# A change to a kernel

A Trainium2 kernel in raw Bass. Each change is traced through the code before it is run; then its result is given, and at the end why.

## The inputs

From the reference program:

~~~python
kernel_name = 'mk_gnn_preln_d4_gnn_r32_7e534f'
~~~

The reference program's inputs, by name, type and shape:

~~~text
x: float32 [3125, 128]
src: int32 [50000]
dst: int32 [50000]
edge_attr_32: float32 [50000, 32]
edge_attr_64: float32 [50000, 64]
edge_type_5: int32 [50000]
node_type_3: int32 [3125]
L0_gnn_We: float32 [3, 64, 128]
L0_gnn_be: float32 [3, 128]
L0_gnn_W1: float32 [3, 128, 128]
L0_gnn_b1: float32 [3, 128]
L0_gnn_W2: float32 [3, 128, 128]
L0_gnn_b2: float32 [3, 128]
L0_gnn_gamma: float32 [3, 128]
L0_gnn_beta: float32 [3, 128]
L1_gnn_WQ: float32 [5, 128, 128]
L1_gnn_WK: float32 [5, 128, 128]
L1_gnn_WV: float32 [5, 128, 128]
L1_gnn_a_vec: float32 [256]
L2_gnn_W_Q: float32 [3, 8, 16, 16]
L2_gnn_W_K: float32 [3, 8, 16, 16]
L2_gnn_W_V: float32 [3, 8, 16, 16]
L2_gnn_W_edge: float32 [5, 8, 16, 16]
L2_gnn_mu: float32 [8, 5]
L2_gnn_W_out: float32 [128, 128]
L2_gnn_b_out: float32 [128]
L2_gnn_ln1_g: float32 [128]
L2_gnn_ln1_b: float32 [128]
L2_gnn_W1: float32 [128, 512]
L2_gnn_b1: float32 [512]
L2_gnn_W2: float32 [512, 128]
L2_gnn_b2: float32 [128]
L2_gnn_ln2_g: float32 [128]
L2_gnn_ln2_b: float32 [128]
L3_gnn_W1: float32 [128, 288]
L3_gnn_b1: float32 [128]
L3_gnn_W2: float32 [128, 128]
L3_gnn_b2: float32 [128]
L3_gnn_Wu: float32 [128, 128]
L3_gnn_bu: float32 [128]
L3_gnn_gamma: float32 [128]
L3_gnn_beta: float32 [128]
~~~

## The kernel

This version passes the check below. Parts that the changes do not touch are left out, as marked.

~~~python
from contextlib import ExitStack
import numpy as np
import concourse.bass as bass
from concourse import mybir
F32 = mybir.dt.float32
I32 = mybir.dt.int32
ALU = mybir.AluOpType
ACT = mybir.ActivationFunctionType
DVE, PE = mybir.EngineType.DVE, mybir.EngineType.PE
AX = mybir.AxisListType.X
P = 128
N, E, D = 3125, 50000, 128
NBLK = (N + P - 1) // P
NPAD = NBLK * P
LASTROWS = N - (NBLK - 1) * P
EA, EB = 64, 32
NREL, NTYPE, NHEAD = 5, 3, 8
HD = D // NHEAD
FF = 4 * D
EP, EC = 125, 400
B = 4
NT = -(-((E + NBLK * (P - 1)) // P) // (2 * B)) * 2 * B
NB = NT // B
REC = EA + EB + 4
SC = 8
FILL = 13
G = 400
NG = NPAD // G
T1W = D + 4
EAB = EA + EB
W2N = D + NHEAD
LN_EPS = 1e-5
BIG = 1e30
def build(nc, a, out):
    ctx = ExitStack()
    with ctx:
        def sb(name, shape, dt=F32):
            return ctx.enter_context(nc.sbuf_tensor(name, shape, dt))
        def sem(name):
            return ctx.enter_context(nc.semaphore(name))
        def dram(name, shape, dt=F32):
            return nc.dram_tensor(name, shape, dt, kind="Internal").ap()
        rec = dram("slot_records", [NT * P, REC])
        eat = dram("edge_attr_T", [NB, EAB, B * P])
        tab0 = dram("table_gine", [NPAD, D])
        tab1 = dram("table_rel", [NPAD * NREL, T1W])
        tab2k = dram("table_keys", [NPAD * NREL, D])
        tab2v = dram("table_values", [NPAD, D])
        tab3 = dram("table_msg", [NPAD, D])
        ident = sb("ident", [P, P])
        iota_n = sb("iota_n", [P, P])
# ... lines 52 to 57 left out
        nb = sb("nb", [P, NT], I32)
        score = sb("score", [P, NT * NHEAD])
        X = sb("X", [P, NBLK, D])
        H = sb("H", [P, NBLK, D])
        AG = sb("AG", [P, NBLK * W2N])
        MX = sb("MX", [P, NBLK, NHEAD])
# ... lines 64 to 84 left out
        bc = sb("bc", [P, 3, D])
        col = sb("col", [P, 16])
        b2row = sb("b2row", [1, D])
        ps = ctx.enter_context(nc.psum_tensor("ps", [P, 8, 512], F32))
        aren = arena[:, :]
        T = [aren[:, i * NPAD:(i + 1) * NPAD] for i in range(5)]
        slotr = sb("slotr", [P, 2, SC], I32)
# ... lines 92 to 96 left out
        t_out = sem("table_out")
        pool_go, act_go, pe_go = (sem(f"{e}_waits_passed") for e in ("pool", "act", "pe"))
        rows_rdy, vals_rdy = sem("rel_rows_ready"), sem("key_rows_ready")
        rows_out = [sem(f"rel_rows_out{h}") for h in range(2)]
# ... lines 101 to 110 left out
        STAGES = (["slots", "records"]
# ... lines 112 to 120 left out
            def __init__(self, eng):
                self.eng, self.n = eng, 0
            def to(self, stage):
                upto = STAGES.index(stage) + 1
                assert upto > self.n, stage
                while self.n < upto:
                    self.n += 1
                    self.eng.drain()
                    self.eng.sem_inc(joined, 1)
                    self.eng.wait_ge(joined, 5 * self.n)
        class Chain:
            def __init__(self, eng, s):
                self.eng, self.s, self.n, self.base = eng, s, 0, 0
            def __call__(self, ins):
                self.n += 1
                ins.then_inc(self.s, 1)
                self.eng.wait_ge(self.s, self.base + self.n)
            def loop(self, start, stop, body, step=1):
                n0 = self.base + self.n
                self.base, self.n = n0, 0
                body(start)
                per = self.n
                with self.eng.Fori(start + step, stop, step) as i:
                    self.base, self.n = (i - start) * (per // step) + n0, 0
                    body(i)
                    assert self.n == per
                self.base, self.n = n0 + per * ((stop - start) // step), 0
        class Steps:
            def __init__(self, eng, s, per):
                self.eng, self.s, self.per, self.m = eng, s, per, per
            def start(self, n):
                assert self.m == self.per, (self.m, self.per)
                self.base, self.m = n * self.per, 0
            def step(self, ins):
                self.m += 1
                ins.then_inc(self.s, 1)
            def done(self):
                self.eng.wait_ge(self.s, self.base + self.m)
        class Batch:
            def __init__(self, r, s, of=0):
                self.r, self.s, self.of = r, s, of
                self.k = r * 4 + s
                self.n = r * 4 + (s + of * NB)
                self.h, self.s4 = s % 2, s % 4
                self.i = r * 2 + (s // 2 + of * (NB // 2))
                self.u = r + (s // 4 + of * (NB // 4))
            def back(self, lag):
                return Batch(self.r, self.s - lag, self.of)
            def has(self, lag):
                return not isinstance(self.k, int) or self.k >= lag
            def real(self):
                return not isinstance(self.k, int) or 0 <= self.k < NB
            def late(self, lag):
                return not isinstance(self.n, int) or self.n >= lag
        def run(eng, stages, of=0):
            deep = max(lag for lag, _ in stages)
            lead = -(-deep // 4) + 1
            def turn(r, s):
                parts = [body(t) for lag, body in stages for t in [Batch(r, s, of).back(lag)] if t.real()]
                parts = [part for part in parts if part is not None]
                while parts:
                    parts = [part for part in parts if next(part, "ended") != "ended"]
# ... lines 183 to 187 left out
            for k in range(NB, NB + deep):
                turn(k // 4, k % 4)
        def halves(eng, body, n):
            for i in range(2):
                for h in range(2):
                    body(i, h, 2 * i + h)
            with eng.Fori(2, n // 2) as i:
                for h in range(2):
                    body(i, h, i * 2 + h)
        def late(k, n):
            return not isinstance(k, int) or k >= n
        def blocks_of(eng, which, t):
            _, values = nc.values_load_multi_w_load_instructions(
                nb[0:1, bass.ds(t.k * B, B)], engines=[which], min_val=0, max_val=NBLK - 1,
                skip_runtime_bounds_check_because="nb counts the blocks that end at or before a tile, cut at NBLK - 1")
            return values
        class Sems:
            def __init__(self, p, *names, gath=False, ea=False):
                self.of = {n: sem(f"{p}_{n}") for n in names}
                self.gath = [sem(f"{p}_gathered{h}") for h in range(4)] if gath else None
                self.ea = [sem(f"{p}_attr_in{h}") for h in range(2)] if ea else None
            def __getitem__(self, name):
                return self.of[name]
# ... lines 211 to 217 left out
                  gath=True)
        qp = Sems("mp", "index", "onehot", "turned", "onehotT", "node", "added", "relu", "sums", "acc", gath=True, ea=True)
        qs = Sems("sort", "chain", "keys", "spread", "perm", "moved", "attr_sb", "fields")
        fill_out, cst, cst2 = sem("records_filled"), sem("constants"), sem("index_constants")
        el_in = sem("edge_list_in")
        cnt_rdy, cnt_ps = sem("counts_ready"), sem("counts_in_psum")
        att_in = [sem(f"attr_rows_in{h}") for h in range(2)]
        rec_rdy = sem("records_built")
        scat = [sem(f"records_scattered{h}") for h in range(2)]
        rin = [sem(f"records_in{h}") for h in range(4)]
        rout = [sem(f"attr_T_out{h}") for h in range(2)]
        fin = sem("result_out")
        cum = aren[0:EP, 0:NBLK * EC].rearrange("p (b c) -> p b c", b=NBLK)
        def spare(n, rows=EP):
            return aren[0:rows, NBLK * EC + n * EC:NBLK * EC + (n + 1) * EC]
        dsti, srci, eti, bki, slot = (spare(n).bitcast(I32) for n in (0, 1, 2, 3, 10))
        bkf, dstf, mask, zero, slotf, tmp = (spare(n) for n in (4, 5, 6, 7, 8, 9))
        fields = AG[0:EP, 0:4 * EC].rearrange("p (c f) -> p c f", f=4)
        iota_t, nbf = score[:, 0:NT], score[:, NT:2 * NT]
        recb = T[2][0:EP, 0:2 * SC * REC].rearrange("p (h c r) -> p h c r", h=2, c=SC)
        recin = T[3][:, 0:4 * B * REC].rearrange("p (h c r) -> p h c r", h=4, c=B)
        fillb = msg[:, :, :, :].rearrange("p a b d -> p (a b d)")[:, 0:FILL * REC].rearrange("p (s r) -> p s r", r=REC)
        keyT = T[4][:, 0:2 * B * P].rearrange("p (h b d) -> p h b d", h=2, b=B)
        perm = T[4][:, 2 * B * P:4 * B * P].rearrange("p (h b d) -> p h b d", h=2, b=B)
        eato = T[1][0:EAB, 0:2 * B * P].rearrange("p (h c) -> p h c", h=2)
        iota_p, iota_pi = pcol[:, 0:1], pcol[:, 1:2].bitcast(I32)
        cnt, prefix, tot, nt_f = (stat[:, q, 0:NBLK] for q in range(4))
        wend, wst, off = (small[:, 0, 0:NBLK], small[:, 1, 0:NBLK], small3[:, 0, 0:NBLK])
        nt_i = small2[:, 0, 0:NBLK].bitcast(I32)
        SK, PW = score[:, 0:NT], score[:, NT:2 * NT]
        XL = AG[:, 0:NPAD].rearrange("p (b d) -> p b d", b=NBLK)
# ... lines 249 to 251 left out
        DEN = MX[:, :, 0:NREL]
        T3 = [t.rearrange("p (b d) -> p b d", b=NBLK) for t in T]
        WK_o, WE = 768, score[:, 0:NREL * D]
        WQV = wt[:, 0:NTYPE * 2 * D].rearrange("p (t c) -> p t c", t=NTYPE)
# ... lines 256 to 262 left out
        def per_block(v):
            return v.unsqueeze(2).to_broadcast([P, NBLK, D])
        def per_feature(v):
            return v.unsqueeze(1).to_broadcast([P, NBLK, D])
        block = ctx.enter_context(nc.Block())
        @block.sync
        def _(sp):
            join = Join(sp)
            w = [0]
            def load(dst, src, **how):
                w[0] += 16
                sp.dma_start(dst, src, **how).then_inc(w_in, 16)
            def landed():
                sp.wait_ge(w_in, w[0])
            def rowbc(q, src):
                load(bc[:, q, :], src.rearrange("(a d) -> a d", a=1).to_broadcast([P, D]))
            def column(j, src):
                load(col[:, j:j + 1], src.rearrange("(d a) -> d a", a=1))
            def table(tab, src, n):
                sp.dma_start(tab.rearrange("(b p) d -> p b d", p=P), src).then_inc(t_out, 16)
                sp.wait_ge(t_out, 16 * n)
            sp.dma_start(dsti, a["dst"].rearrange("(p c) -> p c", p=EP)).then_inc(el_in, 16)
            sp.dma_start(srci, a["src"].rearrange("(p c) -> p c", p=EP)).then_inc(el_in, 16)
            sp.dma_start(eti, a["edge_type_5"].rearrange("(p c) -> p c", p=EP)).then_inc(el_in, 16)
            sp.wait_ge(x_pad, 1)
            load(X[:, 0:NBLK - 1, :], a["x"][0:(NBLK - 1) * P, :].rearrange("(b p) d -> p b d", p=P))
            load(X[0:LASTROWS, NBLK - 1, :], a["x"][(NBLK - 1) * P:N, :])
            rowbc(2, a["L0_gnn_be"][0])
            landed()
            sp.wait_ge(cst2, 3)
            rv = rec.rearrange("(g p s) r -> g p s r", p=P, s=FILL)
            for g in range(NT // FILL):
                sp.dma_start(rv[g], fillb).then_inc(fill_out, 16)
            sp.wait_ge(fill_out, 16 * (NT // FILL))
            sp.wait_ge(el_in, 48)
            join.to("slots")
            e64 = a["edge_attr_64"].rearrange("(p c) d -> p c d", p=EP)
            e32 = a["edge_attr_32"].rearrange("(p c) d -> p c d", p=EP)
            def rows_in(i, h, k):
                if late(k, 2):
                    sp.wait_ge(scat[h], i * (16 * SC))
                sp.dma_start(recb[:, h, :, 0:EA], e64[:, bass.ds(k * SC, SC), :]).then_inc(att_in[h], 16)
                sp.dma_start(recb[:, h, :, EA:EA + EB], e32[:, bass.ds(k * SC, SC), :]).then_inc(att_in[h], 16)
            halves(sp, rows_in, EC // SC)
            for h in range(2):
                sp.wait_ge(scat[h], 16 * SC * (EC // SC // 2))
            join.to("records")
            rt = rec.rearrange("(t p) r -> p t r", p=P)
            for l in range(3):
                load(wt[0:EA, 0:D], a["L0_gnn_We"][l])
                load(wt[:, D:2 * D], a["L0_gnn_W1"][l])
                load(wt[:, 2 * D:3 * D], a["L0_gnn_W2"][l])
                column(0, a["L0_gnn_b1"][l])
                column(1, a["L0_gnn_b2"][l])
# ... lines 317 to 323 left out
                def slots_in(t):
                    if t.late(4):
                        sp.wait_ge(qs["moved"], t.n - 3)
                    sp.dma_start(recin[:, t.s4], rt[:, bass.ds(t.k * B, B), :]).then_inc(rin[t.s4], 16)
                def attrs(t):
                    if t.late(2):
                        sp.wait_ge(qg["edge"], t.n - 1)
                    if l == 0:
                        sp.wait_ge(rout[t.h], t.i * 16 + 16)
                    sp.dma_start(ear[0:EA, t.h, :], eat[bass.ds(t.k, 1), 0:EA, :].rearrange("a p c -> p (a c)")).then_inc(qg.ea[t.h], 16)
                run(sp, [(0, slots_in), (5, attrs)] if l == 0 else [(0, attrs)], l)
                join.to(f"norm{l}")
# ... lines 336 to 399 left out
            def attrs3(t):
                if t.late(2):
                    sp.wait_ge(qp["node"], t.n - 1)
                sp.dma_start(ear[0:EB, t.h, :], eat[bass.ds(t.k, 1), EA:EAB, :].rearrange("a p c -> p (a c)")).then_inc(qp.ea[t.h], 16)
            run(sp, [(0, attrs3)])
            join.to("mp_out")
# ... lines 406 to 409 left out
        @block.gpsimd
        def _(pool):
            join = Join(pool)
            pool.memset(ones[:, :], 1.0).then_inc(cst, 1)
            pool.iota(idx5[:, 0:NT], pattern=[[1, NT]], base=0, channel_multiplier=0).then_inc(cst, 1)
            pool.memset(ident[:, :], 0.0).then_inc(cst, 1)
            pool.memset(tri[:, :], 1.0).then_inc(cst, 1)
            pool.memset(fillb, 0.0).then_inc(cst2, 1)
            pool.wait_ge(cst2, 1)
            pool.memset(fillb[:, :, EA + EB + 1:EA + EB + 2], -1.0).then_inc(cst2, 1)
            pool.iota(iota_pi, pattern=[[0, 1]], base=0, channel_multiplier=1).then_inc(cst2, 1)
            pool.wait_ge(cst, 4)
            pool.affine_select(out=ident[:, :], in_=ident[:, :], compare_op=ALU.not_equal, fill=1.0, base=0,
                               pattern=[[-1, P]], channel_multiplier=1).then_inc(cst, 1)
            pool.affine_select(out=tri[:, :], in_=tri[:, :], compare_op=ALU.is_gt, fill=0.0, base=0,
                               pattern=[[1, P]], channel_multiplier=-1).then_inc(cst, 1)
            join.to("slots")
            def scatter(i, h, k):
                pool.wait_ge(rec_rdy, k + 1)
                pool.sem_inc(pool_go, 1)
                for c in range(SC):
                    pool.indirect_dma_start(
                        out=rec[:, :], out_offset=bass.IndirectOffsetOnAxis(ap=slotr[0:EP, h, c:c + 1], axis=0),
                        in_=recb[:, h, c, :], in_offset=None).then_inc(scat[h], 16)
            halves(pool, scatter, EC // SC)
            def gathers(q, free, table, width, of=0):
                def body(t):
                    pool.wait_ge(q["index"], t.n + 1)
                    if t.late(4):
                        pool.wait_ge(q[free], t.n - 3)
                    pool.sem_inc(pool_go, 1)
                    for j in range(B):
                        pool.indirect_dma_start(
                            out=ring[:, t.s4, j, 0:width], out_offset=None, in_=table[:, :],
                            in_offset=bass.IndirectOffsetOnAxis(ap=idxr[:, t.s4, j:j + 1], axis=0)).then_inc(q.gath[t.s4], 16)
                run(pool, [(0, body)], of)
            for l in range(3):
# ... lines 447 to 460 left out
        def _(dve):
            join = Join(dve)
            ch = Chain(dve, dve_ch)
            V = nc.vector
            norms = [0]
            def tt(o, x, y, op):
                return V.tensor_tensor(o, x, y, op)
            def norm(src, dst, relu=False, gb=False):
                for b in range(NBLK):
                    V.bn_stats(lnst[:, b, :], src[:, b, :]).then_inc(bn_done, 1)
                dve.wait_ge(bn_done, NBLK * (norms[0] + 1))
                m0, v0, m1, v1 = (lnst[:, :, c] for c in (1, 2, 4, 5))
                mean, var, gap = (stat[:, q, 0:NBLK] for q in (0, 1, 2))
                ch(tt(mean, m0, m1, ALU.add))
                ch(tt(gap, m0, m1, ALU.subtract))
                ch(tt(var, v0, v1, ALU.add))
                ch(tt(gap, gap, gap, ALU.mult))
                ch(V.tensor_scalar(mean, mean, 0.5, None, ALU.mult))
                ch(V.scalar_tensor_tensor(var, gap, D / 4, var, ALU.mult, ALU.add))
                ch(V.tensor_scalar(var, var, 1.0 / D, LN_EPS, ALU.mult, ALU.add))
                ch(tt(dst, src, per_block(mean), ALU.subtract))
                norms[0] += 1
                dve.sem_inc(ln_var, 1)
                dve.wait_ge(ln_std, norms[0])
                ch(V.reciprocal(stat[:, 3, 0:NBLK], stat[:, 2, 0:NBLK]))
                if relu:
                    ch(V.scalar_tensor_tensor(dst, dst, 0.0, per_block(stat[:, 3, 0:NBLK]), ALU.max, ALU.mult))
                else:
                    ch(tt(dst, dst, per_block(stat[:, 3, 0:NBLK]), ALU.mult))
                if gb:
                    ch(tt(dst, dst, per_feature(bc[:, 0, :]), ALU.mult))
                    ch(tt(dst, dst, per_feature(bc[:, 1, :]), ALU.add))
            dve.wait_ge(cst, 6)
            dve.wait_ge(cst2, 3)
            ch(V.tensor_copy(iota_p, iota_pi))
            ch(V.tensor_copy(iota_t, idx5[:, 0:NT]))
            ch(V.tensor_copy(iota_n[:, :], idx5[:, 0:P]))
            ch(V.memset(X[:, NBLK - 1, :], 0.0))
            dve.sem_inc(x_pad, 1)
# ... lines 500 to 507 left out
            ch(V.tensor_copy(bkf, bki))
            ch(V.tensor_copy(dstf, dsti))
            ch(V.tensor_copy(fields[:, :, 0], srci))
            ch(V.scalar_tensor_tensor(fields[:, :, 1], bkf, -float(P), dstf, ALU.mult, ALU.add))
            ch(V.tensor_copy(fields[:, :, 2], eti))
            ch(V.scalar_tensor_tensor(fields[:, :, 3], fields[:, :, 0], float(NREL), fields[:, :, 2], ALU.mult, ALU.add))
            def count(b):
                ch(V.tensor_scalar(mask, bkf, iota_n[0:EP, bass.ds(b, 1)], None, ALU.is_equal))
                ch(V.tensor_tensor_scan(tmp, mask, zero, 0.0, ALU.add, ALU.add))
                ch(V.tensor_scalar(cum[:, bass.ds(b, 1), :].rearrange("p a c -> p (a c)"), tmp, 0.0, None, ALU.add))
                ch(V.tensor_scalar(cnt[0:EP, bass.ds(b, 1)], tmp[:, EC - 1:EC], 0.0, None, ALU.add))
            ch.loop(0, NBLK, count)
            dve.sem_inc(cnt_rdy, 1)
            dve.wait_ge(cnt_ps, 1)
            ch(V.tensor_copy(prefix[0:EP], ps[0:EP, 0, 0:NBLK]))
            ch(V.tensor_scalar(tot, ps[:, 1, 0:NBLK], float(P - 1), None, ALU.add))
            ch(V.tensor_copy(nt_i, tot))
            ch(V.tensor_single_scalar(nt_i, nt_i, 7, ALU.arith_shift_right))
            ch(V.tensor_copy(nt_f, nt_i))
            ch(V.memset(off, 0.0))
            ch(V.tensor_tensor_scan(wend, nt_f, off, 0.0, ALU.add, ALU.add))
            ch(tt(wst, wend, nt_f, ALU.subtract))
            ch(V.tensor_scalar(off[0:EP], wst[0:EP], float(P), -1.0, ALU.mult, ALU.add))
            ch(tt(off[0:EP], off[0:EP], prefix[0:EP], ALU.add))
            def place(b):
                ch(V.tensor_scalar(mask, bkf, iota_n[0:EP, bass.ds(b, 1)], None, ALU.is_equal))
                ch(V.scalar_tensor_tensor(tmp, cum[:, bass.ds(b, 1), :].rearrange("p a c -> p (a c)"),
                                          off[0:EP, bass.ds(b, 1)], mask, ALU.add, ALU.mult))
                ch(tt(slotf, slotf, tmp, ALU.add))
                ch(V.scalar_tensor_tensor(nbf, iota_t, wend[:, bass.ds(b, 1)], nbf, ALU.is_ge, ALU.add))
            ch.loop(0, NBLK, place)
            ch(V.tensor_copy(slot, slotf))
            ch(V.tensor_scalar(nbf, nbf, float(NBLK - 1), None, ALU.min))
            ch(V.tensor_copy(nb[:, :], nbf))
            join.to("slots")
            def build_rows(i, h, k):
                dve.wait_ge(att_in[h], i * 32 + 32)
                if late(k, 2):
                    dve.wait_ge(scat[h], i * (16 * SC))
                V.tensor_scalar(slotr[0:EP, h, :], slot[:, bass.ds(k * SC, SC)], 0.0, None, ALU.add).then_inc(rows_ch, 1)
                V.tensor_scalar(recb[:, h, :, EA + EB:REC], fields[:, bass.ds(k * SC, SC), :], 0.0, None,
                                ALU.add).then_inc(rows_ch, 1)
                dve.wait_ge(rows_ch, k * 2 + 2)
                dve.sem_inc(rec_rdy, 1)
            halves(dve, build_rows, EC // SC)
            norm(X[:, :, :], H[:, :, :], relu=True)
            ch(tt(T3[0], H[:, :, :], per_feature(bc[:, 2, :]), ALU.add))
            join.to("records")
            ch(V.tensor_copy(XL, H[:, :, :]))
            def onehot(made, used, buf, t, count):
                depth = buf.shape[1]
                n = count(t)
                if late(n, depth):
                    dve.wait_ge(used, n - (depth - 1))
                if made is qg["onehot"] and t.of == 0:
                    dve.wait_ge(qs["fields"], t.n * 4 + 4)
                tt(buf[:, t.s4 % depth], iota_n[:, :].unsqueeze(1).to_broadcast([P, B, P]),
                   dl[:, bass.ds(t.k * B, B)].unsqueeze(2).to_broadcast([P, B, P]), ALU.is_equal).then_inc(made, 1)
            def onehots(made, used, buf, count=lambda t: t.n):
                def body(t):
                    for _ in range(3):
                        yield
                    onehot(made, used, buf, t, count)
                return body
            def accumulate(q, t, dst, src, op=ALU.add):
                blocks = blocks_of(dve, DVE, t)
                for j in range(B):
                    if t.late(1) or j:
                        dve.wait_ge(q["acc"], t.n * B + j)
                    o = dst(blocks[j])
                    tt(o, o, src(j), op).then_inc(q["acc"], 1)
                    yield
            def into(agg, w):
                return lambda b: agg[:, bass.ds(b, 1), 0:w].rearrange("p a w -> p (a w)")
            def flat(v):
                return v.rearrange("p j d -> p (j d)")
# ... lines 584 to 598 left out
            def sort_places(t):
# ... lines 600 to 609 left out
                tt(perm[:, t.h], iota_n[:, :].unsqueeze(1).to_broadcast([P, B, P]),
                   small3[:, t.s4, 0:B].unsqueeze(2).to_broadcast([P, B, P]), ALU.is_equal).then_inc(qs["perm"], 1)
            def sort_fields(t):
                dve.wait_ge(qs["moved"], t.n + 1)
                f = ps[:, 5, t.h * 64:t.h * 64 + 4 * B].rearrange("p (j c) -> p j c", j=B)
                for dst, c in ((idx1, 0), (dl, 1), (et, 2), (idx5, 3)):
                    V.tensor_scalar(dst[:, bass.ds(t.k * B, B)], f[:, :, c], 0.0, None, ALU.add).then_inc(qs["fields"], 1)
            def acc_gine(t):
                dve.wait_ge(qg["sums"], t.n + 1)
                yield from accumulate(qg, t, into(XL, D), lambda j: ps[:, 2 + t.h, j * P:(j + 1) * P])
            def add_gine(t):
                dve.wait_ge(qg.gath[t.s4], t.u * (16 * B) + 16 * B)
                dve.wait_ge(qg["edge"], t.n + 1)
                if t.late(2):
                    dve.wait_ge(qg["relu"], t.n - 1)
                tt(mraw[:, t.h], ps[:, t.h, :].rearrange("p (j d) -> p j d", j=B), ring[:, t.s4, :, 0:D], ALU.add).then_inc(qg["added"], 1)
# ... lines 626 to 647 left out
            def types(o, t):
                return tt(o, iota_n[:, 0:NREL].unsqueeze(1).to_broadcast([P, B, NREL]),
                          et[:, bass.ds(t.k * B, B)].unsqueeze(2).to_broadcast([P, B, NREL]), ALU.is_equal)
# ... lines 651 to 709 left out
            def rel_pick(t):
                ch_pick.start(t.n)
                R = small2[:, t.s4, 0:B * NREL].rearrange("p (j r) -> p j r", j=B)
# ... lines 713 to 730 left out
            def rel_logit(t):
                ch_d.start(t.n)
                w = B * NREL
                R = small[:, t.s4, 0:w].rearrange("p (j r) -> p j r", j=B)
# ... lines 735 to 761 left out
            def rel_weight(t):
                ch_w.start(t.n)
                R = small[:, t.s4, 0:B * NREL].rearrange("p (j r) -> p j r", j=B)
# ... lines 765 to 775 left out
            def acc_den(t):
                dve.wait_ge(qd["sums"], t.n + 1)
                yield from accumulate(qd, t, into(DEN, NREL), lambda j: ps[:, 4 + t.h, j * NREL:(j + 1) * NREL])
# ... lines 779 to 786 left out
            def rel_message(t):
                ch_r.start(t.n)
                R = small[:, t.s4, 0:B * NREL].rearrange("p (j r) -> p j r", j=B)
# ... lines 790 to 808 left out
            def acc_pair(q, agg, w):
                def body(t):
                    dve.wait_ge(q["sums"], t.n + 1)
                    yield from accumulate(q, t, into(agg, w), lambda j: ps[:, 4 + 2 * t.h + j // 2, (j % 2) * 256:(j % 2) * 256 + w])
                return body
# ... lines 814 to 876 left out
            def tr_logit(t):
                dve.wait_ge(qt["node"], t.n + 1)
                if t.late(4):
                    dve.wait_ge(qt["exp"], t.n - 3)
                tt(small3[:, t.s4, 0:B * NHEAD], score[:, bass.ds(t.k * (B * NHEAD), B * NHEAD)],
                   ps[:, 2 + t.h, 0:B * NHEAD], ALU.subtract).then_inc(qt["logits"], 1)
            def tr_message(t):
                dve.wait_ge(qt["exp"], t.n + 1)
                dve.wait_ge(qt.gath[t.s4], t.u * (16 * B) + 16 * B)
                for j in range(B):
                    ins = tt(msg[:, t.s4, j, 0:D].rearrange("p (g d) -> p g d", g=NHEAD),
                             ring[:, t.s4, j, 0:D].rearrange("p (g d) -> p g d", g=NHEAD),
                             msg[:, t.s4, j, D:W2N].unsqueeze(2).to_broadcast([P, NHEAD, HD]), ALU.mult)
                ins.then_inc(qt["messages"], 1)
# ... lines 891 to 915 left out
            for g in range((NBLK + 3) // 4):
                n = min(4, NBLK - 4 * g)
                dve.wait_ge(nt_ps, g + 1)
                tt(T3[2][:, 4 * g:4 * g + n, :], ps[:, 4 + g % 2, 0:n * P].rearrange("p (b d) -> p b d", b=n),
                   bc[:, 2, :].unsqueeze(1).to_broadcast([P, n, D]), ALU.add).then_inc(nt_free, 1)
            dve.wait_ge(nt_free, (NBLK + 3) // 4)
            join.to("mp_table")
            def mp_add(t):
                dve.wait_ge(qp.gath[t.s4], t.u * (16 * B) + 16 * B)
                dve.wait_ge(qp["node"], t.n + 1)
                if t.late(2):
                    dve.wait_ge(qp["relu"], t.n - 1)
                tt(mraw[:, t.h], ps[:, 2 + t.h, :].rearrange("p (j d) -> p j d", j=B), ring[:, t.s4, :, 0:D], ALU.add).then_inc(qp["added"], 1)
            run(dve, [(4, acc_pair(qp, agg3, D + 1)), (2, mp_add), (0, onehots(qp["onehot"], qp["sums"], oh))])
# ... lines 930 to 936 left out
        def _(act):
            join = Join(act)
            A = nc.scalar
            pn = [0]
            norms = [0]
            def evac(dst, func, bias=0.0, n=1, width=None):
                act.wait_ge(pn_full, pn[0] + 1)
                src = ps[:, 2 * (pn[0] % 2), 0:width]
                A.activation(dst, src, func, bias=bias).then_inc(pn_free, 1)
                pn[0] += 1
            def turned(dst):
                for g in range((NBLK + 3) // 4):
                    n = min(4, NBLK - 4 * g) * P
                    evac(dst[:, g * 512:g * 512 + n], ACT.Copy, width=n)
                act.wait_ge(pn_free, pn[0])
            def product(dst, func, bias):
                for g in range(NG):
                    evac(dst[:, g * G:(g + 1) * G], func, bias, width=G)
                act.wait_ge(pn_free, pn[0])
            def root():
                norms[0] += 1
                act.wait_ge(ln_var, norms[0])
                A.activation(stat[:, 2, 0:NBLK], stat[:, 1, 0:NBLK], ACT.Sqrt).then_inc(ln_std, 1)
            join.to("slots")
            root()
            def stage_indices(q, idx, first=False):
                def body(t):
                    if t.late(4):
                        act.wait_ge(q.gath[t.s4], t.u * (16 * B))
                    if first:
                        act.wait_ge(qs["fields"], t.n * 4 + 4)
                    act.sem_inc(act_go, 1)
                    A.copy(idxr[:, t.s4, :], idx[:, bass.ds(t.k * B, B)]).then_inc(q["index"], 1)
                return body
            def relu(q):
                def body(t):
                    act.wait_ge(q["added"], t.n + 1)
                    if t.late(4):
                        act.wait_ge(q["sums"], t.n - 3)
                    A.activation(msg[:, t.s4, :, 0:D], mraw[:, t.h], ACT.Relu).then_inc(q["relu"], 1)
                return body
            def attrs_out(t):
                act.wait_ge(qs["moved"], t.n + 1)
                if t.late(2):
                    act.wait_ge(rout[t.h], t.i * 16)
                A.activation(eato[:, t.h, :], ps[0:EAB, 4, :], ACT.Copy).then_inc(qs["attr_sb"], 1)
                act.wait_ge(qs["attr_sb"], t.n + 1)
                act.dma_start(eat[bass.ds(t.k, 1), :, :].rearrange("a p c -> p (a c)"), eato[:, t.h, :]).then_inc(rout[t.h], 16)
# ... lines 985 to 1020 left out
            def onehotT(q, count):
                def body(t):
                    n = count(t)
                    act.wait_ge(q["turned"], n + 1)
                    if t.has(2):
                        act.wait_ge(q["node"], n - 1)
                    A.activation(ohT[:, t.h], ps[:, t.h, :].rearrange("p (j d) -> p j d", j=B), ACT.Copy).then_inc(q["onehotT"], 1)
                return body
            def rows_copied(n):
                def body(t):
                    act.wait_ge(qm["rows"], t.n + 1)
                    if t.late(2):
                        act.wait_ge(qm["scanned"], t.n - 1)
                    A.activation(tz[0:B * n, t.h, :], ps[0:B * n, 4 + t.h, 0:2 * P], ACT.Copy).then_inc(qm["rows_sb"], 1)
                return body
            run(act, [(0, stage_indices(qm, idx5)), (4, rows_copied(1))])
            join.to("rel_max")
            def rel_exp(t):
                act.wait_ge(qd["logits"], t.n + 1)
                A.activation(small3[:, t.s4, 2 * B:3 * B], small3[:, t.s4, 0:2 * B:2], ACT.Exp).then_inc(qd["exp"], 1)
# ... lines 1041 to 1061 left out
            def picked(t):
                act.wait_ge(qm["back"], t.n + 1)
                if t.late(4):
                    act.wait_ge(qm["sums"], t.n - 3)
                o = 128 * t.h
                A.activation(gm[:, t.s4, :, 0:NHEAD], ps[:, 6, o:o + B * NHEAD].rearrange("p (j g) -> p j g", j=B), ACT.Copy)
                A.activation(gm[:, t.s4, :, NHEAD:NHEAD + 1], ps[:, 6, o + 32:o + 32 + B * NHEAD].rearrange("p (j g) -> p j g", j=B)[:, :, 0:1],
                             ACT.Copy).then_inc(qm["picked"], 1)
            run(act, [(1, stage_indices(qm, idx5)), (6, rows_copied(NHEAD)), (9, picked), (2, onehotT(qm, lambda t: t.k))], 1)
            join.to("tr_zero")
            def tr_exp(t):
                act.wait_ge(qt["logits"], t.n + 1)
                if t.late(4):
                    act.wait_ge(qt["sums"], t.n - 3)
                A.activation(msg[:, t.s4, :, D:W2N], small3[:, t.s4, 0:B * NHEAD].rearrange("p (j g) -> p j g", j=B), ACT.Exp).then_inc(qt["exp"], 1)
# ... lines 1077 to 1122 left out
        def _(pe):
            join = Join(pe)
            M = nc.tensor
            pn = [0]
            def group():
                if pn[0] >= 2:
                    pe.wait_ge(pn_free, pn[0] - 1)
                pn[0] += 1
                return 2 * ((pn[0] - 1) % 2)
            def turn(src, cols=None):
                for g in range((NBLK + 3) // 4):
                    s = group()
                    for j in range(min(4, NBLK - 4 * g)):
                        o = ps[:, s, j * P:(j + 1) * P] if cols is None else ps[0:1, s, j * P:(j + 1) * P]
                        ins = M.transpose(o, src(4 * g + j), ident[:, :])
                    ins.then_inc(pn_full, 1)
            def turn_all(t):
                turn(lambda b: t[:, b, :])
            def product(*terms):
                for g in range(NG):
                    s = group()
                    for n, (w, x) in enumerate(terms):
                        ins = M.matmul(ps[:, s, 0:G], w, x[:, g * G:(g + 1) * G], start=(n == 0), stop=(n == len(terms) - 1))
                    ins.then_inc(pn_full, 1)
            def turned_back(t):
                turn(lambda b: t[:, b * P:(b + 1) * P])
            pe.wait_ge(cst, 6)
            pe.wait_ge(cnt_rdy, 1)
            M.matmul(ps[0:EP, 0, 0:NBLK], tri[0:EP, 0:EP], cnt[0:EP], start=True, stop=True)
            M.matmul(ps[:, 1, 0:NBLK], ones[0:EP, :], cnt[0:EP], start=True, stop=True).then_inc(cnt_ps, 1)
            join.to("records")
            def sums(q, w, out_of, ready="relu", rhs=None, taken=None):
                def body(t):
                    pe.wait_ge(q["onehot"], t.n + 1)
                    pe.wait_ge(q[ready], t.n + 1)
                    if taken:
                        if t.late(1):
                            pe.wait_ge(q[taken], t.n * 2)
                    elif t.late(2):
                        pe.wait_ge(q["acc"], t.n * B - B)
                    for j in range(B):
                        x = rhs(t, j) if rhs else msg[:, t.s4, j, 0:w]
                        ins = M.matmul(out_of(t, j), oh[:, t.s4, j, :], x, start=True, stop=True)
                    ins.then_inc(q["sums"], 1)
                return body
            def edge_terms(t):
                pe.wait_ge(qg.ea[t.h], t.i * 16 + 16)
                if t.late(2):
                    pe.wait_ge(qg["added"], t.n - 1)
                for j in range(B):
                    ins = M.matmul(ps[:, t.h, j * P:(j + 1) * P], ear[0:EA, t.h, j * P:(j + 1) * P], wt[0:EA, 0:D],
                                   start=True, stop=True)
                ins.then_inc(qg["edge"], 1)
            def keys_spread(t):
                pe.wait_ge(qs["keys"], t.n + 1)
                if t.late(2):
                    pe.wait_ge(rank_sem, t.n * 2 - 3)
                for j in range(B):
                    ins = M.transpose(ps[:, 6 + t.h, j * P:(j + 1) * P], small2[:, t.s4, j:j + 1].to_broadcast([P, P]), ident[:, :])
                ins.then_inc(qs["spread"], 1)
            def moved(t):
                pe.wait_ge(qs["perm"], t.n + 1)
                if t.late(1):
                    pe.wait_ge(qs["attr_sb"], t.n)
                    pe.wait_ge(qs["fields"], t.n * 4)
                for j in range(B):
                    M.matmul(ps[0:EAB, 4, j * P:(j + 1) * P], recin[:, t.s4, j, 0:EAB], perm[:, t.h, j, :], start=True, stop=True)
                for j in range(B):
                    ins = M.matmul(ps[:, 5, t.h * 64 + 4 * j:t.h * 64 + 4 * j + 4], perm[:, t.h, j, :], recin[:, t.s4, j, EAB:REC],
                                   start=True, stop=True)
                ins.then_inc(qs["moved"], 1)
# ... lines 1194 to 1222 left out
            def turn_onehot(q, count, made="onehot", buf=oh):
                def body(t):
                    pe.wait_ge(q[made] if made else onehot_tr, count(t) + 1)
                    if t.has(2):
                        pe.wait_ge(q["onehotT"], count(t) - 1)
                    for j in range(B):
                        ins = M.transpose(ps[:, t.h, j * P:(j + 1) * P], buf[:, t.s4 % buf.shape[1], j, :], ident[:, :])
                    ins.then_inc(q["turned"], 1)
                return body
            def turn_scores(n):
                def body(t):
                    pe.wait_ge(qm["scores"], t.n + 1)
                    if t.late(2):
                        pe.wait_ge(qm["rows_sb"], t.n - 1)
                    M.transpose(ps[0:B * n, 4 + t.h, 0:P], small3[:, t.s4, 0:B * n], ident[:, :])
                    M.transpose(ps[0:B * n, 4 + t.h, P:2 * P], small3[:, t.s4, 32:32 + B * n], ident[:, :]).then_inc(qm["rows"], 1)
                return body
            def turn_maxima(n):
                def body(t):
                    pe.wait_ge(qm["scanned"], t.n + 1)
                    if t.late(1):
                        pe.wait_ge(qm["picked"], t.n)
                    pe.sem_inc(pe_go, 1)
                    o, rows = 128 * t.h, B * n
                    M.transpose(ps[:, 6, o:o + rows], sf[0:rows, t.h, P:2 * P], ident[0:rows, 0:rows])
                    M.transpose(ps[:, 6, o + 32:o + 32 + rows], ne[0:rows, t.h, 1:P + 1], ident[0:rows, 0:rows]).then_inc(qm["back"], 1)
                return body
            def node_rows(q, rhs, out_of, count, free):
                def body(t):
                    pe.wait_ge(q["onehotT"], count(t) + 1)
                    if t.has(2):
                        pe.wait_ge(q[free], t.n - 1)
                    blocks = blocks_of(pe, PE, t)
                    for j in range(B):
                        ins = M.matmul(out_of(t, j), ohT[:, t.h, j, :], rhs(blocks[j]), start=True, stop=True)
                    ins.then_inc(q["node"], 1)
                return body
            def rows_at(v, w):
                return lambda b: v[:, bass.ds(b, 1), 0:w].rearrange("p a w -> p (a w)")
# ... lines 1262 to 1271 left out
            def pair(w):
                return lambda t, j: ps[:, 4 + 2 * t.h + j // 2, (j % 2) * 256:(j % 2) * 256 + w]
# ... lines 1274 to 1337 left out
            def nd_mp(t):
                pe.wait_ge(qp["onehotT"], t.n + 1)
                pe.wait_ge(qp.ea[t.h], t.i * 16 + 16)
                if t.late(2):
                    pe.wait_ge(qp["added"], t.n - 1)
                blocks = blocks_of(pe, PE, t)
                for j in range(B):
                    o = ps[:, 2 + t.h, j * P:(j + 1) * P]
                    M.matmul(o, ear[:, t.h, j * P:(j + 1) * P], wt[:, 0:D], start=True, stop=False)
                    ins = M.matmul(o, ohT[:, t.h, j, :], rows_at(T3[2], D)(blocks[j]), start=False, stop=True)
                ins.then_inc(qp["node"], 1)
# ... lines 1349 to 1359 left out
_INS = ["x", "src", "dst", "edge_attr_32", "edge_attr_64", "edge_type_5", "node_type_3",
# ... lines 1361 to 1365 left out
_TURNED = {"WKT": ("L1_gnn_WK", (0, 2, 1)), "WQT": ("L1_gnn_WQ", (0, 2, 1)), "W3T": ("L3_gnn_W1", (1, 0)),
           "W32T": ("L3_gnn_W2", (1, 0)), "WuT": ("L3_gnn_Wu", (1, 0))}
def kernel(**inputs):
# ... lines 1369 to 1374 left out
    for name, v in laid.items():
        v = np.ascontiguousarray(v)
        arrays[f"in_{name}"] = v
        args[name] = nc.dram_tensor(f"in_{name}", v.shape, mybir.dt.from_np(v.dtype), kind="ExternalInput").ap()
    out = nc.dram_tensor("out_x", (N, D), F32, kind="ExternalOutput").ap()
# ... lines 1380 to 1383 left out
~~~

## The check

Each version is built for the chip and then run in the instruction-level simulator with its race detector on. The run must end, and the outputs must be finite and agree with the reference within bounds. A version can fail by a data race, a semaphore race, a deadlock, NaN or inf, wrong values, a read of memory that it has not written, or a refusal by the build. The simulator fills memory that was never written with NaN and refuses most reads of bytes that still belong to an earlier tile. The race detector takes semaphore waits and drains, with what follows from them, as order. Queue order serves between TensorE's matmuls and transposes, except in the row-tile case below; on another engine it does not order a compute instruction's write after an earlier compute instruction's read, whatever the distance. It also counts as data races, when nothing orders them, two engines on one PSUM bank and 32-partition quadrant, reads included; two matmuls from different row tiles of one tiling mode into one bank and quadrant; and two Pool instructions in which different Q7 cores both read or both write the same 16 partitions, the cores being counted from each operand's start partition. A wait on an engine's compute instruction covers its earlier compute instructions. Most reads of SBUF or PSUM bytes last written under another tensor's name are refused, padding included.

## Change 1, to the kernel above

~~~diff
--- before.py
+++ after.py
@@ -4,6 +4,7 @@
 from concourse import mybir
 F32 = mybir.dt.float32
 I32 = mybir.dt.int32
+U8 = mybir.dt.uint8
 ALU = mybir.AluOpType
 ACT = mybir.ActivationFunctionType
 DVE, PE = mybir.EngineType.DVE, mybir.EngineType.PE
@@ -24,6 +25,8 @@
 REC = EA + EB + 4
 SC = 8
 FILL = 13
+SPARE = 2 * SC * P
+HEAD = 16
 G = 400
 NG = NPAD // G
 T1W = D + 4
@@ -40,7 +43,7 @@
             return ctx.enter_context(nc.semaphore(name))
         def dram(name, shape, dt=F32):
             return nc.dram_tensor(name, shape, dt, kind="Internal").ap()
-        rec = dram("slot_records", [NT * P, REC])
+        rec = dram("slot_records", [NT * P + SPARE, REC])
         eat = dram("edge_attr_T", [NB, EAB, B * P])
         tab0 = dram("table_gine", [NPAD, D])
         tab1 = dram("table_rel", [NPAD * NREL, T1W])
@@ -221,6 +224,7 @@
         fill_out, cst, cst2 = sem("records_filled"), sem("constants"), sem("index_constants")
         el_in = sem("edge_list_in")
         cnt_rdy, cnt_ps = sem("counts_ready"), sem("counts_in_psum")
+        mask_set, off_set, moved_by = sem("block_masks_set"), sem("block_offsets_set"), sem("ranks_moved")
         att_in = [sem(f"attr_rows_in{h}") for h in range(2)]
         rec_rdy = sem("records_built")
         scat = [sem(f"records_scattered{h}") for h in range(2)]
@@ -231,10 +235,11 @@
         def spare(n, rows=EP):
             return aren[0:rows, NBLK * EC + n * EC:NBLK * EC + (n + 1) * EC]
         dsti, srci, eti, bki, slot = (spare(n).bitcast(I32) for n in (0, 1, 2, 3, 10))
-        bkf, dstf, mask, zero, slotf, tmp = (spare(n) for n in (4, 5, 6, 7, 8, 9))
+        bkf, dstf, zero, slotf = (spare(n) for n in (4, 5, 7, 8))
+        masks = H[0:EP, :, :].rearrange("p b d -> p (b d)").bitcast(U8)[:, 0:NBLK * EC].rearrange("p (b c) -> p b c", b=NBLK)
         fields = AG[0:EP, 0:4 * EC].rearrange("p (c f) -> p c f", f=4)
         iota_t, nbf = score[:, 0:NT], score[:, NT:2 * NT]
-        recb = T[2][0:EP, 0:2 * SC * REC].rearrange("p (h c r) -> p h c r", h=2, c=SC)
+        recb = T[2][:, 0:2 * SC * REC].rearrange("p (h c r) -> p h c r", h=2, c=SC)
         recin = T[3][:, 0:4 * B * REC].rearrange("p (h c r) -> p h c r", h=4, c=B)
         fillb = msg[:, :, :, :].rearrange("p a b d -> p (a b d)")[:, 0:FILL * REC].rearrange("p (s r) -> p s r", r=REC)
         keyT = T[4][:, 0:2 * B * P].rearrange("p (h b d) -> p h b d", h=2, b=B)
@@ -290,7 +295,7 @@
             rowbc(2, a["L0_gnn_be"][0])
             landed()
             sp.wait_ge(cst2, 3)
-            rv = rec.rearrange("(g p s) r -> g p s r", p=P, s=FILL)
+            rv = rec[0:NT * P, :].rearrange("(g p s) r -> g p s r", p=P, s=FILL)
             for g in range(NT // FILL):
                 sp.dma_start(rv[g], fillb).then_inc(fill_out, 16)
             sp.wait_ge(fill_out, 16 * (NT // FILL))
@@ -301,13 +306,13 @@
             def rows_in(i, h, k):
                 if late(k, 2):
                     sp.wait_ge(scat[h], i * (16 * SC))
-                sp.dma_start(recb[:, h, :, 0:EA], e64[:, bass.ds(k * SC, SC), :]).then_inc(att_in[h], 16)
-                sp.dma_start(recb[:, h, :, EA:EA + EB], e32[:, bass.ds(k * SC, SC), :]).then_inc(att_in[h], 16)
+                sp.dma_start(recb[0:EP, h, :, 0:EA], e64[:, bass.ds(k * SC, SC), :]).then_inc(att_in[h], 16)
+                sp.dma_start(recb[0:EP, h, :, EA:EA + EB], e32[:, bass.ds(k * SC, SC), :]).then_inc(att_in[h], 16)
             halves(sp, rows_in, EC // SC)
             for h in range(2):
                 sp.wait_ge(scat[h], 16 * SC * (EC // SC // 2))
             join.to("records")
-            rt = rec.rearrange("(t p) r -> p t r", p=P)
+            rt = rec[0:NT * P, :].rearrange("(t p) r -> p t r", p=P)
             for l in range(3):
                 load(wt[0:EA, 0:D], a["L0_gnn_We"][l])
                 load(wt[:, D:2 * D], a["L0_gnn_W1"][l])
@@ -413,12 +418,14 @@
             pool.memset(ones[:, :], 1.0).then_inc(cst, 1)
             pool.iota(idx5[:, 0:NT], pattern=[[1, NT]], base=0, channel_multiplier=0).then_inc(cst, 1)
             pool.memset(ident[:, :], 0.0).then_inc(cst, 1)
+            pool.memset(T[2][:, 0:2 * SC * REC], 0.0).then_inc(cst, 1)
+            pool.iota(slotr[:, :, :], pattern=[[SC * P, 2], [P, SC]], base=NT * P, channel_multiplier=1).then_inc(cst, 1)
             pool.memset(tri[:, :], 1.0).then_inc(cst, 1)
             pool.memset(fillb, 0.0).then_inc(cst2, 1)
             pool.wait_ge(cst2, 1)
             pool.memset(fillb[:, :, EA + EB + 1:EA + EB + 2], -1.0).then_inc(cst2, 1)
             pool.iota(iota_pi, pattern=[[0, 1]], base=0, channel_multiplier=1).then_inc(cst2, 1)
-            pool.wait_ge(cst, 4)
+            pool.wait_ge(cst, 6)
             pool.affine_select(out=ident[:, :], in_=ident[:, :], compare_op=ALU.not_equal, fill=1.0, base=0,
                                pattern=[[-1, P]], channel_multiplier=1).then_inc(cst, 1)
             pool.affine_select(out=tri[:, :], in_=tri[:, :], compare_op=ALU.is_gt, fill=0.0, base=0,
@@ -429,7 +436,7 @@
                 pool.sem_inc(pool_go, 1)
                 for c in range(SC):
                     pool.indirect_dma_start(
-                        out=rec[:, :], out_offset=bass.IndirectOffsetOnAxis(ap=slotr[0:EP, h, c:c + 1], axis=0),
+                        out=rec[:, :], out_offset=bass.IndirectOffsetOnAxis(ap=slotr[:, h, c:c + 1], axis=0),
                         in_=recb[:, h, c, :], in_offset=None).then_inc(scat[h], 16)
             halves(pool, scatter, EC // SC)
             def gathers(q, free, table, width, of=0):
@@ -466,11 +473,15 @@
             def tt(o, x, y, op):
                 return V.tensor_tensor(o, x, y, op)
             def norm(src, dst, relu=False, gb=False):
+                for _ in norm_parts(src, dst, relu, gb):
+                    pass
+            def norm_parts(src, dst, relu=False, gb=False):
                 for b in range(NBLK):
                     V.bn_stats(lnst[:, b, :], src[:, b, :]).then_inc(bn_done, 1)
                 dve.wait_ge(bn_done, NBLK * (norms[0] + 1))
                 m0, v0, m1, v1 = (lnst[:, :, c] for c in (1, 2, 4, 5))
                 mean, var, gap = (stat[:, q, 0:NBLK] for q in (0, 1, 2))
+                yield
                 ch(tt(mean, m0, m1, ALU.add))
                 ch(tt(gap, m0, m1, ALU.subtract))
                 ch(tt(var, v0, v1, ALU.add))
@@ -478,7 +489,9 @@
                 ch(V.tensor_scalar(mean, mean, 0.5, None, ALU.mult))
                 ch(V.scalar_tensor_tensor(var, gap, D / 4, var, ALU.mult, ALU.add))
                 ch(V.tensor_scalar(var, var, 1.0 / D, LN_EPS, ALU.mult, ALU.add))
+                yield
                 ch(tt(dst, src, per_block(mean), ALU.subtract))
+                yield
                 norms[0] += 1
                 dve.sem_inc(ln_var, 1)
                 dve.wait_ge(ln_std, norms[0])
@@ -490,7 +503,7 @@
                 if gb:
                     ch(tt(dst, dst, per_feature(bc[:, 0, :]), ALU.mult))
                     ch(tt(dst, dst, per_feature(bc[:, 1, :]), ALU.add))
-            dve.wait_ge(cst, 6)
+            dve.wait_ge(cst, 8)
             dve.wait_ge(cst2, 3)
             ch(V.tensor_copy(iota_p, iota_pi))
             ch(V.tensor_copy(iota_t, idx5[:, 0:NT]))
@@ -511,12 +524,16 @@
             ch(V.scalar_tensor_tensor(fields[:, :, 1], bkf, -float(P), dstf, ALU.mult, ALU.add))
             ch(V.tensor_copy(fields[:, :, 2], eti))
             ch(V.scalar_tensor_tensor(fields[:, :, 3], fields[:, :, 0], float(NREL), fields[:, :, 2], ALU.mult, ALU.add))
-            def count(b):
-                ch(V.tensor_scalar(mask, bkf, iota_n[0:EP, bass.ds(b, 1)], None, ALU.is_equal))
-                ch(V.tensor_tensor_scan(tmp, mask, zero, 0.0, ALU.add, ALU.add))
-                ch(V.tensor_scalar(cum[:, bass.ds(b, 1), :].rearrange("p a c -> p (a c)"), tmp, 0.0, None, ALU.add))
-                ch(V.tensor_scalar(cnt[0:EP, bass.ds(b, 1)], tmp[:, EC - 1:EC], 0.0, None, ALU.add))
-            ch.loop(0, NBLK, count)
+            def block_mask(b):
+                V.tensor_scalar(masks[:, b, :], bkf, float(b), None, ALU.is_equal).then_inc(mask_set, 1)
+            block_mask(0)
+            for b in range(NBLK):
+                if b + 1 < NBLK:
+                    block_mask(b + 1)
+                dve.wait_ge(mask_set, b + 1)
+                V.tensor_tensor_scan(cum[:, b, :], masks[:, b, :], zero, 0.0, ALU.add, ALU.add).then_inc(cnt_rdy, 1)
+            dve.wait_ge(cnt_rdy, NBLK)
+            ch(V.tensor_copy(cnt[0:EP], cum[:, :, EC - 1]))
             dve.sem_inc(cnt_rdy, 1)
             dve.wait_ge(cnt_ps, 1)
             ch(V.tensor_copy(prefix[0:EP], ps[0:EP, 0, 0:NBLK]))
@@ -529,29 +546,42 @@
             ch(tt(wst, wend, nt_f, ALU.subtract))
             ch(V.tensor_scalar(off[0:EP], wst[0:EP], float(P), -1.0, ALU.mult, ALU.add))
             ch(tt(off[0:EP], off[0:EP], prefix[0:EP], ALU.add))
-            def place(b):
-                ch(V.tensor_scalar(mask, bkf, iota_n[0:EP, bass.ds(b, 1)], None, ALU.is_equal))
-                ch(V.scalar_tensor_tensor(tmp, cum[:, bass.ds(b, 1), :].rearrange("p a c -> p (a c)"),
-                                          off[0:EP, bass.ds(b, 1)], mask, ALU.add, ALU.mult))
-                ch(tt(slotf, slotf, tmp, ALU.add))
-                ch(V.scalar_tensor_tensor(nbf, iota_t, wend[:, bass.ds(b, 1)], nbf, ALU.is_ge, ALU.add))
-            ch.loop(0, NBLK, place)
+            dve.sem_inc(off_set, 1)
+            for b in range(NBLK):
+                dve.wait_ge(moved_by, b + 1)
+                ch(V.copy_predicated(slotf, masks[:, b, :], cum[:, b, :]))
             ch(V.tensor_copy(slot, slotf))
-            ch(V.tensor_scalar(nbf, nbf, float(NBLK - 1), None, ALU.min))
-            ch(V.tensor_copy(nb[:, :], nbf))
             join.to("slots")
             def build_rows(i, h, k):
                 dve.wait_ge(att_in[h], i * 32 + 32)
                 if late(k, 2):
                     dve.wait_ge(scat[h], i * (16 * SC))
                 V.tensor_scalar(slotr[0:EP, h, :], slot[:, bass.ds(k * SC, SC)], 0.0, None, ALU.add).then_inc(rows_ch, 1)
-                V.tensor_scalar(recb[:, h, :, EA + EB:REC], fields[:, bass.ds(k * SC, SC), :], 0.0, None,
+                V.tensor_scalar(recb[0:EP, h, :, EA + EB:REC], fields[:, bass.ds(k * SC, SC), :], 0.0, None,
                                 ALU.add).then_inc(rows_ch, 1)
                 dve.wait_ge(rows_ch, k * 2 + 2)
                 dve.sem_inc(rec_rdy, 1)
-            halves(dve, build_rows, EC // SC)
-            norm(X[:, :, :], H[:, :, :], relu=True)
-            ch(tt(T3[0], H[:, :, :], per_feature(bc[:, 2, :]), ALU.add))
+            def beside():
+                for b in range(NBLK):
+                    ch(V.scalar_tensor_tensor(nbf, iota_t, wend[:, b:b + 1], nbf, ALU.is_ge, ALU.add))
+                    if b % 5 == 4:
+                        yield
+                ch(V.tensor_scalar(nbf, nbf, float(NBLK - 1), None, ALU.min))
+                ch(V.tensor_copy(nb[:, :], nbf))
+                yield
+                yield from norm_parts(X[:, :, :], H[:, :, :], relu=True)
+                yield
+                ch(tt(T3[0], H[:, :, :], per_feature(bc[:, 2, :]), ALU.add))
+                yield
+            other = beside()
+            for k in range(HEAD):
+                build_rows(k // 2, k % 2, k)
+                next(other, None)
+            for _ in other:
+                pass
+            with dve.Fori(HEAD // 2, EC // SC // 2) as i:
+                for h in range(2):
+                    build_rows(i, h, i * 2 + h)
             join.to("records")
             ch(V.tensor_copy(XL, H[:, :, :]))
             def onehot(made, used, buf, t, count):
@@ -957,6 +987,9 @@
                 norms[0] += 1
                 act.wait_ge(ln_var, norms[0])
                 A.activation(stat[:, 2, 0:NBLK], stat[:, 1, 0:NBLK], ACT.Sqrt).then_inc(ln_std, 1)
+            act.wait_ge(off_set, 1)
+            for b in range(NBLK):
+                A.activation(cum[:, b, :], cum[:, b, :], ACT.Identity, bias=off[0:EP, b:b + 1]).then_inc(moved_by, 1)
             join.to("slots")
             root()
             def stage_indices(q, idx, first=False):
@@ -1146,8 +1179,8 @@
                     ins.then_inc(pn_full, 1)
             def turned_back(t):
                 turn(lambda b: t[:, b * P:(b + 1) * P])
-            pe.wait_ge(cst, 6)
-            pe.wait_ge(cnt_rdy, 1)
+            pe.wait_ge(cst, 8)
+            pe.wait_ge(cnt_rdy, NBLK + 1)
             M.matmul(ps[0:EP, 0, 0:NBLK], tri[0:EP, 0:EP], cnt[0:EP], start=True, stop=True)
             M.matmul(ps[:, 1, 0:NBLK], ones[0:EP, :], cnt[0:EP], start=True, stop=True).then_inc(cnt_ps, 1)
             join.to("records")
~~~

### Trace

1. Hunks in order.
- `U8`, `SPARE` = 2048, `HEAD` = 16; `rec` grows by 2048 rows.
- New semaphores `mask_set`, `off_set`, `moved_by`.
- `mask` and `tmp` go; `masks` is a uint8 view of `H[0:EP]`; `recb` spans 128 partitions.
- SP: `rv` and `rt` are cut to `NT * P` rows; attribute loads target `recb[0:EP]`.
- Pool: a memset of `T[2][:, 0:1600]`, an iota into `slotr`, `cst` wait 4 to 6; the scatter uses 128 partitions.
- DVE: `norm_parts` generator; `cst` wait 8; `count` unrolled; `place` becomes `copy_predicated`; `nbf`, `nb`, the first norm and `T3[0]` interleave with `build_rows`.
- ACT: in-place `Identity` on `cum` with bias `off`.
- PE: waits `cst` 8, `cnt_rdy` 26.

2. Sizes. NBLK = 25, NPAD = 3200. NT: 50000 + 25·127 = 53175, floor by 128 is 415, rounded up to a multiple of 8 gives 416 = 32·13. `rec` has 53248 + 2048 rows. `cum` covers arena columns 0 to 9999. `spare(n)` starts at 10000 + 400n and `spare(10)` ends at 14400. `T[2]` is columns 6400 to 9599, `T[3]` 9600 to 12799, `T[0]` 0 to 3199. So `recb`, columns 6400 to 7999, lies inside `cum`: blocks 16 to 19. `masks` needs 10000 of the 12800 bytes in an `H` row.

3. Is the Pool memset ordered with the `cum` writes that overlay it? It increments `cst` fourth; DVE passes `dve.wait_ge(cst, 8)` before any scan. The scans overwrite partitions 0 to 124 only, so partitions 125 to 127 keep zeros. Later the loads fill columns 0 to 95 and `build_rows` 96 to 99 of each record in partitions 0 to 124. Every byte the 128-partition scatter reads has a writer under the name `arena`. The SP loads into `recb` follow `join.to("slots")`, where ACT and DVE drain, so they come after the last `cum` access.

4. `cst` counts. Pool increments: ones, idx5, ident, T[2], slotr, tri, giving 6, then `pool.wait_ge(cst, 6)`, then two `affine_select` giving 8. All increments come from Pool, and both outside waits ask for the final 8. The two new Pool instructions start at partition 0 like their neighbours and write bytes no neighbour touches, so no Q7 core meets another's partitions. The `cst2` waits are unchanged at 1 and 3.

5. Spare rows. The iota gives `NT*P + h*1024 + c*128 + p`. Highest: 53248 + 1024 + 896 + 127 = 55295, the last row of 55296. `build_rows` overwrites `slotr[0:EP]` after the join, so partitions 125 to 127 keep distinct rows per (h, c, p). The Trainium skill, "DMA: Bandwidth & Descriptors", requires unique indices within one scatter; real slots stay below 53248, so that holds. The same spare row is rewritten at chunk k + 2. Is that write ordered? DVE waits `scat[h] >= i * 128` before `rec_rdy` rises, and Pool waits `rec_rdy >= k + 1`. For k = 2: `scat[0] >= 128` covers all eight scatters of chunk 0. For k = 49: `scat[1] >= 3072`. Each DMA still adds 16. The spare rows are outside `rv` and `rt`, so they are never read.

6. Count loop. b = 0: masks 0 and 1 are issued, wait `mask_set >= 1`, scan 0. b = 12: mask 13 issued, wait 13, scan 12. b = 24: wait 25. `mask_set` has one incrementing engine. The scans write disjoint blocks. `bkf` came through `ch`; `zero` is initialised in lines left out and was read by the old scan. `dve.wait_ge(cnt_rdy, NBLK)` precedes the `cnt` copy, shape [125, 25]; the `sem_inc` makes 26, which PE waits for. The value 26 needs all 25 scans and the increment that follows the chained copy, so only one history meets it. The first writer of `H` is now `block_mask`, under its own name.

7. ACT pass. `off_set` rises after the chained `off` sum. The `cnt` copy that read `cum` was chained earlier, so the ACT overwrite follows it. The bias is an fp32 `[125, 1]` pointer in SBUF at partition 0. Values stay under 2^24; identity has a 1 ULP generation budget, and the int conversion of `slot` follows. DVE reads block b after `moved_by >= b + 1`; ACT is by then on other blocks.

8. `copy_predicated(slotf, masks[:, b, :], cum[:, b, :])`. Each edge is in exactly one block, so each element receives `cum + off`, the value the old masked sum gave. Both SBUF inputs start at partition 0, which satisfies the start-partition check that the Trainium skill, "VectorE: DVE Perf Modes", names for `CopyPredicated`. `slotf` was initialised for the old accumulation in lines 500 to 507, left out and unchanged. On the argument order and on uint8 as scan input or mask, the Trainium skill does not say; a 1-byte operand may start at any address.

9. Moved `nbf` work and aliasing. `wend` is `small[:, 0]`, written before the join. `beside` has 5 yields in the loop, 1 after `nb`, 3 in `norm_parts`, then 2: 11 in all, finished within 16 trips. Does the norm clobber inputs? `mean`, `var`, `gap` take `stat[:, 0:3]` (`cnt`, `prefix`, `tot`), all dead after the join; `wend` is not in `stat`. Writing `H` over `masks` follows the chained predicated copies. `T3[0]` overlays `cum` blocks 0 to 7, clear of `recb`, `slot` and `fields`. `nb` is first read after `join.to("records")`.

10. Can the earlier norm deadlock or read `X` early? SP passes `landed()` before the slots join. ACT runs `root()` straight after that join and waits `ln_var >= 1`; DVE raises it in the tenth `next`, then waits `ln_std >= 1`, which ACT gives with no other dependency. Pool and SP meanwhile only wait for `rec_rdy` and `scat`. The chained `mean` subtraction precedes `ln_var`, as before.

11. Loop and chain. `Fori(8, 25)` covers k = 16 to 49. First trip: `att_in[0] >= 288`, the ninth pair of loads; `scat[0] >= 1024`; `rows_ch >= 34`; k = 15 left `rows_ch` at 32. With the register `k`, `late` is true. `ch` is not called inside the loop, so its plain count stays right, and the removed `ch.loop` calls carried only their own chain waits. PSUM reads in banks 0 and 1 still follow `cnt_ps`. The bodies left out are not touched by the diff.

12. Weighing. No printed line gives an unordered access, a wait that cannot be met, or an unwritten read. The riskiest new access is the repeated scatter into the spare rows from partitions 125 to 127, closed by `dve.wait_ge(scat[h], i * (16 * SC))` ahead of `rec_rdy`; next is ACT's overwrite of `cum`, closed by `act.wait_ge(off_set, 1)`. The remaining doubt is whether the build accepts the uint8 operands. The version is expected to pass.

Verdict before the run: it passes the check (chance of passing: 77 in 100).

### Result

The version passed the check.

## Why change 1 passed

A near version failed with a data race:

~~~text
RaceCondition: Serialization hazard (Pool instruction with Q7 core 6 writing SBUF partitions 96-111 then Pool instruction with Q7 core 0 writing SBUF partitions 96-111): the earlier instruction is Pool instruction #8 and engine Pool is only synchronized with Pool instructions through #4 when the current instruction issues; two Q7 cores both reading, or both writing, the same 16 SBUF partitions at the same time can corrupt data and hang the Pool engine (seen on trn2 hardware). Make the Pool engine wait for the earlier instruction's completion before it issues the current one.
Earlier instruction:
[cut]
~~~

From that version to this one:

~~~diff
--- before.py
+++ after.py
@@ -419,5 +419,5 @@
             pool.iota(idx5[:, 0:NT], pattern=[[1, NT]], base=0, channel_multiplier=0).then_inc(cst, 1)
             pool.memset(ident[:, :], 0.0).then_inc(cst, 1)
-            pool.memset(T[2][96:P, 0:2 * SC * REC], 0.0).then_inc(cst, 1)
+            pool.memset(T[2][:, 0:2 * SC * REC], 0.0).then_inc(cst, 1)
             pool.iota(slotr[:, :, :], pattern=[[SC * P, 2], [P, SC]], base=NT * P, channel_multiplier=1).then_inc(cst, 1)
             pool.memset(tri[:, :], 1.0).then_inc(cst, 1)
~~~

The scatter now reads all 128 partitions of `recb`, so partitions 125 to 127 need a writer, and `pool.memset(T[2][:, 0:2 * SC * REC], 0.0)` is that writer. It stands among Pool instructions with no wait between them until `pool.wait_ge(cst2, 1)`. The rule comes from the message: two Pool instructions in which different Q7 cores both write the same 16 partitions need a wait, whatever bytes they write, the cores being counted from the operand's start partition.

The near version wrote `T[2][96:P, 0:2 * SC * REC]`. With start 96, core 0 writes partitions 96 to 111. A neighbour starting at partition 0 gives those partitions to core 6 (16·6 = 96). That is the pair of cores in the message. The earlier instruction, Pool #8, is cut; it is likely one of the writes to `ones`, `idx5` or `ident` that precede the memset unwaited. The message reports the hazard as seen on trn2: corrupt data or a hung Pool engine.

Here every instruction of that unwaited group spans the partitions from 0, so each core keeps the same 16 partitions and this rule asks for no wait. The wider memset also covers partitions 0 to 124 of `cum` blocks 16 to 19; `dve.wait_ge(cst, 8)` puts the scans after it. A chip run: not run.

The trace in hindsight. Step 4 decided it: the new memset and iota start at partition 0 like their neighbours. Its added ground, that the bytes are disjoint, carries no weight against this hazard; the near version's bytes were disjoint too and it failed. Steps 6 and 8 rested on left-out lines for the initial contents of `zero` and `slotf`, step 7 on a guess about Identity being exact enough for slot numbers. The result settles these for the simulator, and settles that the build accepts uint8 `masks` in the scan and in `copy_predicated`. Step 12 ranked the spare-row scatter as riskiest; the near run points at the memset's start partition.

To carry over. When a Pool instruction is added among unwaited Pool neighbours, compare the start partitions of the operands: where both instructions read or both write the same 16 partitions, a different start puts another Q7 core on them, and disjoint bytes do not remove the need for a wait.
